# A change to a kernel

A Trainium2 kernel in raw Bass. Each change is traced through the code before it is run; then its result is given, and at the end why.

## The inputs

From the reference program:

~~~python
kernel_name = 'mk_audio_tower_d1_tok_audfeat1024_r4_6f4d16'
~~~

The reference program's inputs, by name, type and shape:

~~~text
x: float32 [8, 750, 256]
L0_tok_conv_w: float32 [256, 256, 2]
L0_tok_conv_b: float32 [256]
L0_tok_ln_gamma: float32 [256]
L0_tok_ln_beta: float32 [256]
L0_attn_Wq: float32 [1024, 256]
L0_attn_Wk: float32 [256, 256]
L0_attn_Wv: float32 [256, 256]
L0_attn_Wo: float32 [256, 1024]
L0_ffn_wg1: float32 [256, 64]
L0_ffn_bg1: float32 [64]
L0_ffn_wg2: float32 [64, 8]
L0_ffn_w_in: float32 [8, 256, 512]
L0_ffn_w_out: float32 [8, 512, 256]
~~~

## The kernel

This version passes the check below. Parts that the changes do not touch are left out, as marked.

~~~python
import concourse.bass as bass
from concourse import mybir
from contextlib import ExitStack
F32 = mybir.dt.float32
F32R = mybir.dt.float32r
I32 = mybir.dt.int32
U32 = mybir.dt.uint32
ALU = mybir.AluOpType
ACT = mybir.ActivationFunctionType
AX = mybir.AxisListType
BATCHES, FRAMES, DM = 8, 750, 256
SEQ = FRAMES // 2
P = 128
TT = -(-SEQ // P)
LAST = SEQ - (TT - 1) * P
QW = SEQ + SEQ % 2
TOK = BATCHES * SEQ
HEADS, KV, HD = 16, 4, 64
PAIRS = HEADS // 2
# ... lines 20 to 23 left out
EXPERTS, HID, TOPK, GATE = 8, 512, 2, 64
CAP = TOK + P
ROW = DM + 2
FT = (TOK * TOPK + EXPERTS * (P - 1)) // P
NOWHERE = EXPERTS * CAP
# ... lines 29 to 35 stand in the diff
assert REG == 2 * W1 and REG <= 512
LAG = 2
NP_ = 4
LATE_PAIRS = {1: PAIRS - 2, 4: PAIRS - 1}
LOWER, UPPER = slice(0, 64), slice(64, 128)
NR = 4
# ... lines 42 to 47 stand in the diff
WO = ["w0", "w1", "w2"]
XT = ["xt0", "xt1", "xt2"]
CV = ["cv0", "cv1", "cv2"]
X2T = ["x2t0", "x2t1"]
XNT = ["xnt0", "xnt1"]
RK = ["tri", "tot"]
def jobs_of(back, front, attention=True):
# ... lines 55 to 67 left out
class Turn:
    def __init__(self, b):
        self.b = b
        self.attention = not (isinstance(b, int) and b in (-1, BATCHES))
# ... lines 72 to 80 left out
            names, self.base = jobs_of(True, self.front), b * PER_TURN
        start = 0 if not isinstance(self.base, int) else self.base % 3
# ... lines 83 to 88 stand in the diff
    def upto(self, name):
        return self.base + (self.local[name] - FIRST_JOB + 1)
# ... lines 91 to 104 left out
def sent(b):
    return b * (16 * TOPK * TT)
class Link:
    def __init__(self, sem, engine):
        self.sem, self.engine, self.n = sem, engine, 0
# ... lines 110 to 113 left out
def build(nc, x, conv_w, conv_b, gamma, beta, wq, wk, wv, wo, wg1, bg1, wg2, w_in, w_out, xs, ys, rs_dram, out):
    ctx = ExitStack()
    with ctx:
        def sem(name):
            return ctx.enter_context(nc.semaphore(name))
        def sb(stack, name, shape, dt=F32):
            return stack.enter_context(nc.sbuf_tensor(name, shape, dt))
        keep = ctx
# ... lines 122 to 152 left out
        carry = sb(keep, "carry", [P, TT + 1, EXPERTS])
        carry0 = sb(keep, "carry0", [P, EXPERTS])
# ... lines 155 to 161 left out
        padi = sb(keep, "padi", [1, EXPERTS], I32)
        cntf = sb(keep, "cntf", [P, EXPERTS])
# ... lines 164 to 176 stand in the diff
        past = sb(keep, "past", [1, FT])
        rowh = sb(keep, "rowh", [1, FT])
        table = sb(keep, "table", [1, 2, FT], I32)
        pad_rows = sb(keep, "pad_rows", [P, ROW])
        tick_dve = sb(keep, "tick_dve", [1, 1])
# ... lines 182 to 187 stand in the diff
        gamma_b = sb(early, "gamma_b", [P, DM])
        beta_b = sb(early, "beta_b", [P, DM])
        xth = sb(early, "xth", [P, TT, 2 * DM], F32R)
# ... lines 191 to 196 stand in the diff
        rstd1 = sb(early, "rstd1", [P, TT])
# ... lines 198 to 231 stand in the diff
        act_h = sb(late, "act_h", [P, 2, HID])
# ... lines 233 to 240 stand in the diff
        S_BANK, O_BANK, G_BANK = 0, 3, 5
# ... lines 242 to 249 left out
        filled = sem("filled")
        drained = sem("drained")
# ... lines 252 to 256 left out
        pv_done = sem("pv_done")
# ... lines 258 to 262 left out
        normed = sem("normed")
# ... lines 264 to 267 left out
        h1_ready = sem("h1_ready")
# ... lines 269 to 277 left out
        scattered = sem("scattered")
        dve_link = sem("dve_link")
        pool_link = sem("pool_link")
        pad_ready = sem("pad_ready")
# ... lines 282 to 288 stand in the diff
        fx_filled = sem("fx_filled")
# ... lines 290 to 297 left out
        fy_done = sem("fy_done")
# ... lines 299 to 301 left out
        fin_ready = sem("fin_ready")
# ... lines 303 to 313 stand in the diff
        @block.sync
        def _(sp):
# ... lines 316 to 327 left out
            for i, w in enumerate((wk, wv)):
                at = ST_KV + i * 2 * KV * HD
# ... lines 330 to 347 left out
            def spread_recip(n, slot):
# ... lines 349 to 351 left out
                sp.wait_ge(rsums_out, (n + 1) * 16)
# ... lines 353 to 358 stand in the diff
                    if p == 0 and not (isinstance(b, int) and b == 0):
                        spread_recip(n - 1, (p - 1) % NR)
                    spread_sums(n, p % NR)
                    if p > 0:
# ... lines 363 to 405 stand in the diff
            for b in range(BATCHES):
# ... lines 407 to 409 left out
                sp.dma_start(fin_in[0:LAST, b, TT - 1, :],
                             ys[b * SEQ + (TT - 1) * P:(b + 1) * SEQ, :]).then_inc(fin_loaded[b], 16)
        @block.gpsimd
        def _(pool):
            g = nc.gpsimd
            link = Link(pool_link, pool)
            def tick(before):
                pool.wait_ge(ticked, before + 1)
                g.tensor_tensor(tick_pool[:, :], eps_c[0:1, 0:1], eps_c[0:1, 0:1], ALU.add).then_inc(ticked, 1)
# ... lines 419 to 473 left out
            def front_affine(b):
# ... lines 475 to 477 left out
                g.tensor_tensor(h_batch(b), xsum[:, :, :],
                                beta_b[:, :].unsqueeze(1).to_broadcast([P, TT, DM]),
                                ALU.add).then_inc(h1_ready, 1)
            def front(b):
# ... lines 482 to 491 stand in the diff
                            out=xs, out_offset=bass.IndirectOffsetOnAxis(ap=slot[:, t, k:k + 1], axis=0),
                            in_=payload[:, k, t, :], in_offset=None,
                            bounds_check=EXPERTS * CAP - 1, oob_is_err=False).then_inc(scattered, 16)
            def divide(n, p):
                slot = p % NR
                pool.wait_ge(recip_in[slot], recip_uses(n, p) * 32)
                for half in range(2):
                    rows = slice(64 * half, 64 * half + 64)
# ... lines 500 to 542 left out
            turn(Turn(BATCHES - 1))
# ... lines 544 to 561 stand in the diff
            F = ACT.Copy
            for src, dst in ((conv_b, bias2), (gamma, gamma_b), (beta, beta_b)):
                act.dma_start(dst[:, :], src.partition_broadcast(P)).then_inc(consts_in, 16)
# ... lines 565 to 592 left out
            def turn(tn):
# ... lines 594 to 606 left out
                for p in range(PAIRS):
# ... lines 608 to 627 left out
                    if p == 4 and tn.back:
                        copy_rows(b - 1)
                    if p == 5 and tn.back:
# ... lines 631 to 636 stand in the diff
            def gate(tn):
                act.wait_ge(filled, tn.upto("g"))
                s.activation(gate_t[:, :], general(tn, "g", TT * P)[0:GATE, :], ACT.Gelu,
                             bias=bg1_sb[:, 0:1]).then_inc(gate_ready, 1)
# ... lines 641 to 661 stand in the diff
            def gelu(n, u):
                act.wait_ge(fh_filled, n + 1)
                s.activation(act_h[:, u % 2, :], ps[:, 2 + u % 2, :], ACT.Gelu).then_inc(gelued, 1)
            def ft_high(n, u):
                for half, cols in enumerate(HALVES):
                    act.wait_ge(ft_filled, n * 2 + (half + 1))
                    s.activation(fhh[:, u % 2, cols], ps[:, 4 + half, 0:HID // 2], F).then_inc(ft_hi, 1)
# ... lines 669 to 674 stand in the diff
                    if more or u + 2 < UNROLL:
                        fx_high(j + 2, u + 2)
# ... lines 677 to 683 stand in the diff
                act.wait_ge(fin_ready, b + 1)
# ... lines 685 to 690 left out
        def _(dve):
            v = nc.vector
            link = Link(dve_link, dve)
            def tick():
                return v.memset(tick_dve[:, :], 0.0)
# ... lines 696 to 741 left out
            def residual(tn, b):
                for t in range(TT):
                    dve.wait_ge(filled, tn.upto(WO[t]))
                    v.tensor_tensor(h_tile(b, t), general(tn, WO[t], DM), h_tile(b, t), ALU.add
                                    ).then_inc(drained, 1)
                dve.wait_ge(drained, tn.upto(WO[TT - 1]))
                moments(lambda t: h_tile(b, t), mv3, 2, stats3)
            def back_xn(b):
                if not isinstance(b, int) or b > 0:
                    dve.wait_ge(scattered, sent(b))
                norm(lambda t: payload[:, 0, t, 0:DM], lambda t: h_tile(b, t), mv3, rstd3, 2, b + 1, xn2_ready)
            def x2t_copy(tn):
                for c in range(2):
                    dve.wait_ge(filled, tn.upto(X2T[c]))
                    v.tensor_copy(x2t[:, c, :], general(tn, X2T[c], TT * P)).then_inc(drained, 1)
            def shift(tn, b):
                dve.wait_ge(filled, tn.upto("l"))
                src = general(tn, "l", TT * EXPERTS).rearrange("p (t e) -> p t e", t=TT)
                link(v.tensor_reduce(mx[:, :, :], src, AX.X, ALU.max))
                v.tensor_tensor(shifted[:, :, :], src, mx[:, :, :].to_broadcast([P, TT, EXPERTS]),
                                ALU.subtract).then_inc(shift_ready, 1)
                dve.wait_ge(shift_ready, b + 1)
                tick().then_inc(drained, 2)
            def choose(b):
# ... lines 766 to 790 left out
            def slots(tn, b):
                dve.wait_ge(filled, tn.upto("tot"))
                tot = general(tn, "tot", TT * EXPERTS).rearrange("p (t e) -> p t e", t=TT)
                tri = general(tn, "tri", TT * EXPERTS).rearrange("p (t e) -> p t e", t=TT)
                for t in range(TT):
                    link(v.tensor_tensor(carry[:, t + 1, :], carry[:, t, :], tot[:, t, :], ALU.add))
                link(v.tensor_tensor(rank[:, :, :], carry[:, 0:TT, :], tri, ALU.add))
                tick().then_inc(drained, 2)
                v.tensor_tensor(pick0[:, :, :], hot0[:, :, :], rank[:, :, :], ALU.mult)
                v.tensor_copy(carry[:, 0, :], carry[:, TT, :])
                link(v.tensor_tensor(pick1[:, :, :], hot1[:, :, :], rank[:, :, :], ALU.mult))
                v.tensor_reduce(slotf[:, :, 0:1], pick0[:, :, :], AX.X, ALU.add)
                link(v.tensor_reduce(slotf[:, :, 1:2], pick1[:, :, :], AX.X, ALU.add))
                link(v.tensor_tensor(slotg[:, :, :], slotf[:, :, :], beyond[:, :, :], ALU.add))
                v.tensor_copy(slot[:, :, :], slotg[:, :, :]).then_inc(slots_ready, 1)
# ... lines 806 to 874 left out
            def turn(tn):
                b = tn.b
                qk_low(tn)
                for p in range(PAIRS):
# ... lines 879 to 897 left out
                        front_norm(b + 1)
# ... lines 899 to 904 stand in the diff
                        if tn.back:
# ... lines 906 to 908 left out
                    if p == 5 and tn.back:
                        shift(tn, b - 1)
                        choose(b - 1)
                    if p == 6 and tn.front:
# ... lines 913 to 975 stand in the diff
                                ALU.subtract).then_inc(fx_lo, 1)
            def ft_low(n, u):
                for half, cols in enumerate(HALVES):
                    dve.wait_ge(ft_hi, n * 2 + (half + 1))
                    v.tensor_tensor(fhl[:, u % 2, cols], ps[:, 4 + half, 0:HID // 2], fhh[:, u % 2, cols].bitcast(F32),
                                    ALU.subtract).then_inc(ft_lo, 1)
            def gated(n, u, reuse):
# ... lines 983 to 993 stand in the diff
                    gated(j, u, None if head and u < 3 else i * 32 + (16 * (u // 3)))
# ... lines 995 to 1001 stand in the diff
            dve.wait_ge(fin_clear, 1)
            for b in range(BATCHES):
# ... lines 1004 to 1006 left out
                v.tensor_tensor(o, o, h_batch(b), ALU.add).then_inc(fin_ready, 1)
        @block.tensor
        def _(pe):
# ... lines 1010 to 1015 stand in the diff
                    pe.wait_ge(drained, n - 2)
# ... lines 1017 to 1021 left out
            def transposes(tn):
                for t in range(TT):
                    claim(tn, XT[t])
                    dst = general(tn, XT[t])
# ... lines 1026 to 1081 left out
            def values(n, p):
                pe.wait_ge(masked, n + 1)
                buf = prob[:, p % NP_, :]
                for half in range(2):
# ... lines 1086 to 1088 left out
                    dst = ps[:, O_BANK + half, :]
# ... lines 1090 to 1093 left out
                    t_.matmul(dst[:, 2 * P:QW], vo[0:LAST, 2, g, :], r[0:LAST, W0:REG],
                              start=False, stop=True).then_inc(pv_done, 1)
            def output(tn, b):
                pe.wait_ge(normed, (b + 1) * PAIRS)
                for t in range(TT):
                    claim(tn, WO[t])
                    rows = P if t < TT - 1 else QW - t * P
                    for c in range(PAIRS):
# ... lines 1102 to 1107 stand in the diff
                    claim(tn, X2T[c])
                    dst = general(tn, X2T[c], TT * P)
                    for t in range(TT):
                        last = t_.transpose(dst[:, t * P:(t + 1) * P], payload[:, 0, t, c * P:(c + 1) * P],
                                            ident[:, :])
                    last.then_inc(filled, 1)
            def router_hidden(tn, b):
                claim(tn, "g")
                pe.wait_ge(drained, tn.upto(X2T[1]))
                for c in range(2):
                    last = t_.matmul(general(tn, "g", TT * P)[0:GATE, :], wg1_sb[:, c, :], x2t[:, c, :],
                                     start=(c == 0), stop=(c == 1))
                last.then_inc(filled, 1)
            def router_logits(tn, b):
                claim(tn, "l")
                pe.wait_ge(gate_ready, b + 1)
                for t in range(TT):
                    last = t_.matmul(general(tn, "l")[:, t * EXPERTS:(t + 1) * EXPERTS],
                                     gate_t[:, t * P:(t + 1) * P], wg2_sb[:, :], start=True, stop=True)
                last.then_inc(filled, 1)
            def counts(tn, b):
                pe.wait_ge(chosen_ready, b + 1)
                for name, m in (("tri", before_m), ("tot", ones_m)):
                    claim(tn, name)
                    t_.matmul(general(tn, name, TT * EXPERTS), m[:, :],
                              chosen[:, :, :].rearrange("p t e -> p (t e)"), start=True, stop=True
                              ).then_inc(filled, 1)
# ... lines 1135 to 1177 left out
            turns(pe.Fori, turn)
# ... lines 1179 to 1189 stand in the diff
                    pe.wait_ge(fx_lo, n - 1)
# ... lines 1191 to 1194 left out
            def up(n, u, e):
                pe.wait_ge(fx_lo, n + 1)
                if not isinstance(n, int) or n >= 2:
# ... lines 1198 to 1204 stand in the diff
                for half in range(2):
                    if not isinstance(n, int) or n >= 1:
                        pe.wait_ge(ft_lo, n * 2 + (half - 1))
                    for c in (2 * half, 2 * half + 1):
                        last = t_.transpose(ps[:, 4 + half, c % 2 * P:(c % 2 + 1) * P],
# ... lines 1210 to 1235 stand in the diff
                        up(j + 1, u + 1, after)
                    if more or u + 2 < UNROLL:
                        row_transposes(j + 2, u + 2, i if u + 2 < UNROLL else i + 1)
                    down(j, u, e)
                    e = after
            pe.wait_ge(table_ready, 1)
# ... lines 1242 to 1249 stand in the diff
def kernel(x, L0_tok_conv_w, L0_tok_conv_b, L0_tok_ln_gamma, L0_tok_ln_beta, L0_attn_Wq, L0_attn_Wk, L0_attn_Wv,
# ... lines 1251 to 1277 left out
    xs = nc.dram_tensor("expert_rows", (NOWHERE + P, ROW), F32).ap()
# ... lines 1279 to 1284 left out
~~~

## The check

Each version is built for the chip and then run in the instruction-level simulator with its race detector on. The run must end, and the outputs must be finite and agree with the reference within bounds. A version can fail by a data race, a semaphore race, a deadlock, NaN or inf, wrong values, a read of memory that it has not written, or a refusal by the build. The simulator fills memory that was never written with NaN and refuses most reads of bytes that still belong to an earlier tile.

## Change 1, to the kernel above

~~~diff
--- before.py
+++ after.py
@@ -29,7 +29,13 @@
 OFF = 1 << 20
 UNROLL = 6
 HALVES = (slice(0, HID // 2), slice(HID // 2, HID))
-EARLY_EXPERTS = 4
+LISTED = BATCHES - 2
+FIRST = 24
+REST = FT - FIRST
+EW = 4 * 2 * HID
+DURING = 4
+assert FIRST % UNROLL == 0 and FIRST > 2 * UNROLL
+assert P * FIRST + EXPERTS * (P - 1) <= LISTED * SEQ * TOPK
 assert FT % UNROLL == 0 and TT == 3 and SEQ <= WINDOW + P
 W0, W1, W2 = QW, QW - P, QW - 2 * P
 REG = W0 + W2
@@ -42,6 +48,9 @@
 SR = 8
 SW = QW // SR
 assert QW % SR == 0
+AT_TRANSPOSES, AT_HIDDEN, AT_LOGITS, AT_SLOTS = 2, 3, 4, 6
+SPLITS = [(e, half) for e in range(EXPERTS) for half in range(2)]
+SPLIT_FROM = 4
 EARLY_Q = 6
 QKV = ["k0", "k1"] + [f"q{j}" for j in range(EARLY_Q)] + ["v0", "v1", "v2"]
 LATE_QS = [f"q{j}" for j in range(EARLY_Q, PAIRS)]
@@ -83,6 +92,8 @@
         self.local = {name: k for k, name in enumerate(names)}
         self.bank_start = start
     def bank(self, name):
+        if not self.attention and self.b == BATCHES and name not in WO:
+            return 2
         return (self.bank_start + self.local[name]) % 3
     def before(self, name):
         return self.base + (self.local[name] - FIRST_JOB)
@@ -164,13 +175,15 @@
         cnti = sb(keep, "cnti", [P, EXPERTS], I32)
         cnts = sb(keep, "cnts", [P, EXPERTS], I32)
         tilesf = sb(keep, "tilesf", [P, EXPERTS])
+        starts = sb(keep, "starts", [P, EXPERTS])
+        done = sb(keep, "done", [P, EXPERTS])
+        onward = sb(keep, "onward", [P, EXPERTS])
         ends = sb(keep, "ends", [P, EXPERTS])
         lag_rows = sb(keep, "lag_rows", [P, EXPERTS])
         iota_j = sb(keep, "iota_j", [1, FT])
         tile_j = sb(keep, "tile_j", [1, FT])
         total1 = sb(keep, "total1", [1, 1])
         over = sb(keep, "over", [1, FT, EXPERTS])
-        overw = sb(keep, "overw", [1, FT, EXPERTS])
         expf = sb(keep, "expf", [1, FT])
         rowf = sb(keep, "rowf", [1, FT])
         rowg = sb(keep, "rowg", [1, FT])
@@ -182,6 +195,10 @@
         tick_pool = sb(keep, "tick_pool", [1, 1])
         eps_c = sb(keep, "eps_c", [P, TT])
         early = ExitStack()
+        qs = sb(early, "qs", [P, 2, PAIRS, QW], F32R)
+        kh = sb(early, "kh", [P, KV, TT * P], F32R)
+        kl = sb(early, "kl", [P, KV, TT * P], F32R)
+        scores_bytes = 4 * (2 * PAIRS * QW + 2 * KV * TT * P)
         x_sb = sb(early, "x_sb", [P, TT, 2 * DM])
         xsum = sb(early, "xsum", [P, TT, DM])
         bias2 = sb(early, "bias2", [P, DM])
@@ -191,6 +208,14 @@
         xtl = sb(early, "xtl", [P, TT, 2 * DM], F32R)
         y_sb = sb(early, "y_sb", [P, TT, DM])
         xn = y_sb
+        xnh = sb(early, "xnh", [P, 2, TT * P], F32R)
+        xnl = sb(early, "xnl", [P, 2, TT * P], F32R)
+        cwh = sb(early, "cwh", [P, 4, DM], F32R)
+        cwl = sb(early, "cwl", [P, 4, DM], F32R)
+        wqh = sb(early, "wqh", [P, 2, HEADS * HD], F32R)
+        wql = sb(early, "wql", [P, 2, HEADS * HD], F32R)
+        wkvh = sb(early, "wkvh", [P, 2, 2, KV * HD], F32R)
+        wkvl = sb(early, "wkvl", [P, 2, 2, KV * HD], F32R)
         stats = sb(early, "stats", [P, TT, 6])
         mv1 = sb(early, "mv1", [P, TT, 2])
         ve1 = sb(early, "ve1", [P, TT])
@@ -198,34 +223,21 @@
         mv2 = sb(early, "mv2", [P, TT, 2])
         ve2 = sb(early, "ve2", [P, TT])
         rstd2 = sb(early, "rstd2", [P, TT])
-        xnh = sb(early, "xnh", [P, 2, TT * P], F32R)
-        xnl = sb(early, "xnl", [P, 2, TT * P], F32R)
-        qs = sb(early, "qs", [P, 2, PAIRS, QW], F32R)
-        kh = sb(early, "kh", [P, KV, TT * P], F32R)
-        kl = sb(early, "kl", [P, KV, TT * P], F32R)
+        prob = sb(early, "prob", [P, NP_, 3 * REG])
         vo = sb(early, "vo", [P, TT, KV, P])
-        prob = sb(early, "prob", [P, NP_, 3 * REG])
+        causal = sb(early, "causal", [P, P])
+        win_causal = sb(early, "win_causal", [P, 2 * W2])
+        before_ring = (TT * 2 * DM + TT * DM + 3 * DM + 2 * TT * 2 * DM + TT * DM + 4 * TT * P + 8 * DM
+                       + 4 * HEADS * HD + 8 * KV * HD + NP_ * 3 * REG + TT * KV * P + P + 2 * W2 + TT * 14)
+        sb(early, "before_ring", [P, max(6 * EW - before_ring, 1)])
         ring = sb(early, "ring", [P, NR, 2, QW])
         sums = sb(early, "sums", [2 * SR, NR, SW])
         rsums = sb(early, "rsums", [2 * SR, NR, SW])
         recip = sb(early, "recip", [P, NR, QW])
         ot = sb(early, "ot", [P, PAIRS, QW])
-        cwh = sb(early, "cwh", [P, 4, DM], F32R)
-        cwl = sb(early, "cwl", [P, 4, DM], F32R)
-        wqh = sb(early, "wqh", [P, 2, HEADS * HD], F32R)
-        wql = sb(early, "wql", [P, 2, HEADS * HD], F32R)
-        wkvh = sb(early, "wkvh", [P, 2, 2, KV * HD], F32R)
-        wkvl = sb(early, "wkvl", [P, 2, 2, KV * HD], F32R)
         wo_sb = sb(early, "wo_sb", [P, PAIRS, DM])
-        causal = sb(early, "causal", [P, P])
-        win_causal = sb(early, "win_causal", [P, 2 * W2])
         early.close()
         late = ExitStack()
-        wih = sb(late, "wih", [P, EXPERTS * 2 * HID], F32R)
-        wil = sb(late, "wil", [P, EXPERTS * 2 * HID], F32R)
-        woh = sb(late, "woh", [P, EXPERTS * 4 * DM], F32R)
-        wol = sb(late, "wol", [P, EXPERTS * 4 * DM], F32R)
-        raw = sb(late, "raw", [P, 2, 2, 2 * HID])
         xt_rows = sb(late, "xt_rows", [P, UNROLL, ROW])
         fxh = sb(late, "fxh", [P, 2, 2 * P], F32R)
         fxl = sb(late, "fxl", [P, 2, 2 * P], F32R)
@@ -233,8 +245,13 @@
         fhh = sb(late, "fhh", [P, 2, HID], F32R)
         fhl = sb(late, "fhl", [P, 2, HID], F32R)
         y_rows = sb(late, "y_rows", [P, 3, DM])
+        work_bytes = 4 * (UNROLL * ROW + 4 * 2 * P + 6 * HID + 3 * DM)
+        assert work_bytes <= scores_bytes
+        sb(late, "behind_work", [P, (scores_bytes - work_bytes) // 4])
+        ew = sb(late, "ew", [P, EXPERTS * EW], F32R)
         late.close()
         final = ExitStack()
+        sb(final, "before_sums", [P, scores_bytes // 4])
         fin_in = sb(final, "fin_in", [P, BATCHES, TT, 2 * DM])
         final.close()
         ps = ctx.enter_context(nc.psum_tensor("ps", [P, 8, 512], F32))
@@ -282,7 +299,7 @@
         ticked = sem("ticked")
         pad_done = sem("pad_done")
         table_ready = sem("table_ready")
-        raw_in = [[sem(f"raw_in{i}{half}") for half in range(2)] for i in range(2)]
+        raw_in = [[sem(f"raw_in{e}_{half}") for half in range(2)] for e in range(EXPERTS)]
         exp_hi = sem("exp_hi")
         exp_lo = sem("exp_lo")
         rows_in = [sem(f"rows_in{i}") for i in range(UNROLL)]
@@ -303,11 +320,14 @@
         fin_stored = sem("fin_stored")
         block = ctx.enter_context(nc.Block())
         def general(turn, name, width=512):
-            return ps[:, G_BANK + turn.bank(name), 0:width]
+            at = 256 if not turn.attention and name == RK[1] else 0
+            return ps[:, G_BANK + turn.bank(name), at:min(at + width, 512)]
         def h_tile(b, t):
             return h_all[:, bass.ds((b * TT + t) * DM, DM)]
         def h_batch(b):
             return h_all[:, bass.ds(b * (TT * DM), TT * DM)].rearrange("p (t d) -> p t d", t=TT)
+        def weight(e, half, low):
+            return ew[:, e * EW + (2 * half + low) * 2 * HID:e * EW + (2 * half + low + 1) * 2 * HID]
         stage = prob[:, :, :].rearrange("p n c -> p (n c)")
         ST_CONV, ST_Q = 0, 4 * DM
         ST_KV = ST_Q + 2 * HEADS * HD
@@ -353,6 +373,13 @@
                 for half in range(2):
                     sp.dma_start(recip[64 * half:64 * half + 64, slot, :],
                                  rs_dram[slot, half, :].partition_broadcast(64)).then_inc(recip_in[slot], 16)
+            def load_expert(e, half):
+                if e == 0 and half == 0:
+                    sp.wait_ge(filled, Turn(BATCHES - 1).upto(LATE_QS[-1]))
+                    sp.wait_ge(h1_ready, BATCHES)
+                sp.dma_start(weight(e, half, 1).bitcast(F32).rearrange("p (c o) -> p c o", c=2 + 2 * half),
+                             (w_in, w_out)[half][e, :, :].rearrange("(c p) o -> p c o", p=P)
+                             ).then_inc(raw_in[e][half], 16)
             def turn_loads(b, load):
                 for p in range(PAIRS):
                     n = b * PAIRS + p
@@ -363,43 +390,43 @@
                         spread_recip(n - 1, (p - 1) % NR)
                     if p == 1 and load:
                         load()
+                    if isinstance(b, int) and b == BATCHES - 1:
+                        load_expert(*SPLITS[p])
             turn_loads(0, lambda: next_x(2))
             with sp.Fori(3, BATCHES) as loaded:
                 turn_loads(loaded - 2, lambda: next_x(loaded))
             turn_loads(BATCHES - 2, None)
             turn_loads(BATCHES - 1, None)
             spread_recip(BATCHES * PAIRS - 1, (PAIRS - 1) % NR)
-            last = Turn(BATCHES)
-            sp.wait_ge(filled, last.upto("w2"))
-            sp.wait_ge(drained, last.upto("w2"))
-            def load_expert(e):
-                for half, w in enumerate((w_in, w_out)):
-                    if e >= 2:
-                        sp.wait_ge(exp_lo, 2 * (e - 2) + half + 1)
-                    c = 2 if half == 0 else 4
-                    sp.dma_start(raw[:, e % 2, half, :].rearrange("p (c o) -> p c o", c=c),
-                                 w[e, :, :].rearrange("(c p) o -> p c o", p=P)).then_inc(raw_in[e % 2][half], 16)
-            for e in range(EARLY_EXPERTS):
-                load_expert(e)
-            sp.wait_ge(pad_ready, 1)
-            for e in range(EXPERTS):
-                row = sp.value_load(padi[0:1, e:e + 1], min_val=0, max_val=NOWHERE - P)
-                sp.dma_start(xs[bass.ds(row, P), :], pad_rows[:, :]).then_inc(pad_done, 16)
-            sp.wait_ge(table_ready, 1)
-            sp.wait_ge(pad_done, 16 * (EXPERTS + 1))
-            sp.wait_ge(scattered, sent(BATCHES))
             def load_rows(j, u, reuse):
                 row = sp.value_load(table[0:1, 1, bass.ds(j, 1)], min_val=0, max_val=NOWHERE)
                 if reuse is not None:
                     sp.wait_ge(y_out[u % 3], reuse)
                 sp.dma_start(xt_rows[:, u, :], xs[bass.ds(row, P), :]).then_inc(rows_in[u], 16)
+            def load_six(i):
+                for u in range(UNROLL):
+                    load_rows(i * UNROLL + u, u, i * 32 - 16 + 16 * (u // 3))
+            sp.wait_ge(pv_done, 2 * BATCHES * PAIRS)
+            for e, half in ((4, 0), (4, 1), (5, 0), (5, 1)):
+                load_expert(e, half)
+            sp.wait_ge(table_ready, 1)
+            sp.wait_ge(scattered, sent(LISTED))
             for u in range(UNROLL):
                 load_rows(u, u, None)
-            for e in range(EARLY_EXPERTS, EXPERTS):
-                load_expert(e)
-            with sp.Fori(1, FT // UNROLL) as i:
-                for u in range(UNROLL):
-                    load_rows(i * UNROLL + u, u, i * 32 - 16 + 16 * (u // 3))
+            sp.wait_ge(filled, Turn(BATCHES).upto("w2"))
+            for e, half in ((6, 0), (6, 1), (7, 0), (7, 1)):
+                load_expert(e, half)
+            with sp.Fori(1, FIRST // UNROLL) as i:
+                load_six(i)
+            sp.wait_ge(pad_ready, 1)
+            for e in range(EXPERTS):
+                row = sp.value_load(padi[0:1, e:e + 1], min_val=0, max_val=NOWHERE - P)
+                sp.dma_start(xs[bass.ds(row, P), :], pad_rows[:, :]).then_inc(pad_done, 16)
+            sp.wait_ge(table_ready, 2)
+            sp.wait_ge(pad_done, 16 * (EXPERTS + 1))
+            sp.wait_ge(scattered, sent(BATCHES))
+            with sp.Fori(FIRST // UNROLL, FT // UNROLL) as i:
+                load_six(i)
             sp.wait_ge(fin_clear, 1)
             for u in range(3):
                 sp.wait_ge(y_out[u], 16 * (FT // 3))
@@ -482,10 +509,10 @@
                 rstd(0, mv1, ve1, rstd1, b + 1)
                 front_affine(b)
                 rstd(1, mv2, ve2, rstd2, b + 1)
-            def dispatch(b):
+            def dispatch(b, tiles=0):
                 pool.wait_ge(slots_ready, b + 1)
                 pool.wait_ge(copy_ready, b + 1)
-                tick(b)
+                tick(b + tiles)
                 for t in range(TT):
                     for k in range(TOPK):
                         g.indirect_dma_start(
@@ -544,18 +571,22 @@
             late_divides(BATCHES - 1, lambda: None)
             dispatch(BATCHES - 2)
             rstd(2, mv3, ve3, rstd3, BATCHES)
-            dispatch(BATCHES - 1)
-            def scatter(j_done, u, fresh):
+            def scatter(j_done, u):
                 pool.wait_ge(fy_done, j_done)
-                tick(j_done + (BATCHES - 1))
+                last_dispatched = not isinstance(j_done, int) or j_done > AT_SLOTS + 1
+                tick(j_done + (BATCHES - 1 if last_dispatched else BATCHES - 2))
                 g.indirect_dma_start(
                     out=ys.rearrange("t (k d) -> (t k) d", k=TOPK),
                     out_offset=bass.IndirectOffsetOnAxis(ap=xt_rows[:, u, DM:DM + 1].bitcast(I32), axis=0),
                     in_=y_rows[:, u % 3, :], in_offset=None,
                     bounds_check=TOPK * TOK - 1, oob_is_err=False).then_inc(y_out[u % 3], 16)
-            with pool.Fori(0, FT // UNROLL) as i:
+            for j in range(2 * UNROLL):
+                if j == AT_SLOTS + 1:
+                    dispatch(BATCHES - 1, AT_SLOTS + 1)
+                scatter(j + 1, j % UNROLL)
+            with pool.Fori(2, FT // UNROLL) as i:
                 for u in range(UNROLL):
-                    scatter(i * UNROLL + (u + 1), u, False)
+                    scatter(i * UNROLL + (u + 1), u)
         @block.scalar
         def _(act):
             s = nc.scalar
@@ -631,6 +662,8 @@
                         router_exp(b - 1)
                     if p == 6 and tn.front:
                         xnt_hi(tn)
+                    if isinstance(b, int) and b == BATCHES - 1 and p >= SPLIT_FROM:
+                        expert_hi(*SPLITS[p - SPLIT_FROM])
             def copy_rows(b):
                 act.wait_ge(xn2_ready, b + 1)
                 s.activation(payload[:, 1, :, 0:DM], payload[:, 0, :, 0:DM], F).then_inc(copy_ready, 1)
@@ -641,21 +674,22 @@
             def router_exp(b):
                 act.wait_ge(shift_ready, b + 1)
                 s.activation(expd[:, :, :], shifted[:, :, :], ACT.Exp).then_inc(expd_ready, 1)
+            def expert_hi(e, half):
+                act.wait_ge(raw_in[e][half], 16)
+                s.activation(weight(e, half, 0), weight(e, half, 1).bitcast(F32), F).then_inc(exp_hi, 1)
             turns(act.Fori, turn)
-            def expert_hi(e):
-                for half, dst in enumerate((wih, woh)):
-                    act.wait_ge(raw_in[e % 2][half], 16 * (e // 2 + 1))
-                    s.activation(dst[:, e * 1024:(e + 1) * 1024], raw[:, e % 2, half, :], F).then_inc(exp_hi, 1)
             last = Turn(BATCHES)
             for pair in (PAIRS - 2, PAIRS - 1):
                 raise_a((BATCHES - 1) * PAIRS + pair, pair)
-            expert_hi(0)
-            copy_rows(BATCHES - 1)
-            expert_hi(1)
-            gate(last)
-            router_exp(BATCHES - 1)
-            for e in range(2, EXPERTS):
-                expert_hi(e)
+            for e, half in SPLITS[PAIRS - SPLIT_FROM:]:
+                expert_hi(e, half)
+            def beside(j):
+                if j == AT_TRANSPOSES:
+                    copy_rows(BATCHES - 1)
+                if j == AT_HIDDEN:
+                    gate(last)
+                if j == AT_LOGITS + 1:
+                    router_exp(BATCHES - 1)
             def fx_high(n, u):
                 act.wait_ge(fx_filled, n + 1)
                 s.activation(fxh[:, u % 2, :], ps[:, u % 2, 0:2 * P], F).then_inc(fx_hi, 1)
@@ -669,6 +703,8 @@
             def six(base, more):
                 for u in range(UNROLL):
                     j = base + u
+                    if isinstance(j, int):
+                        beside(j)
                     ft_high(j, u)
                     if more or u + 1 < UNROLL:
                         gelu(j + 1, u + 1)
@@ -677,7 +713,9 @@
             fx_high(0, 0)
             fx_high(1, 1)
             gelu(0, 0)
-            with act.Fori(0, FT // UNROLL - 1) as i:
+            six(0, True)
+            six(UNROLL, True)
+            with act.Fori(2, FT // UNROLL - 1) as i:
                 six(i * UNROLL, True)
             six(FT - UNROLL, False)
             for b in range(BATCHES):
@@ -899,6 +937,8 @@
                     if p == 2:
                         if tn.front:
                             front_moments(b + 1)
+                        if isinstance(b, int) and b == BATCHES - 1:
+                            first_table()
                         if tn.back:
                             residual(tn, b - 1)
                     if p == 3:
@@ -913,63 +953,102 @@
                         xnt_lo(tn, hi_count(b, PAIRS + 5))
                     if p > LAG:
                         invert(n - LAG - 1, p - LAG - 1)
-            def expert_lo(e):
-                for half, (dst, high) in enumerate(((wil, wih), (wol, woh))):
-                    dve.wait_ge(exp_hi, 2 * e + half + 1)
-                    v.tensor_tensor(dst[:, e * 1024:(e + 1) * 1024], raw[:, e % 2, half, :],
-                                    high[:, e * 1024:(e + 1) * 1024].bitcast(F32), ALU.subtract
-                                    ).then_inc(exp_lo, 1)
+                    if isinstance(b, int) and b == BATCHES - 1 and p >= SPLIT_FROM:
+                        expert_lo(*SPLITS[p - SPLIT_FROM])
+            def expert_lo(e, half):
+                dve.wait_ge(exp_hi, 2 * e + half + 1)
+                v.tensor_tensor(weight(e, half, 1), weight(e, half, 1).bitcast(F32),
+                                weight(e, half, 0).bitcast(F32), ALU.subtract).then_inc(exp_lo, 1)
+            def prefix(tiles):
+                link(v.tensor_copy(ends[:, 0:1], tiles[:, 0:1]))
+                for e in range(1, EXPERTS):
+                    link(v.tensor_tensor(ends[:, e:e + 1], ends[:, e - 1:e], tiles[:, e:e + 1], ALU.add))
+            def whole_tiles(extra):
+                link(v.tensor_tensor(cntf[:, :], carry[:, 0, :], carry0[:, :], ALU.subtract))
+                link(v.tensor_scalar(cntf[:, :], cntf[:, :], float(extra), None, ALU.add))
+                link(v.tensor_copy(cnti[:, :], cntf[:, :]))
+                link(v.tensor_scalar(cnts[:, :], cnti[:, :], 7, None, ALU.logical_shift_right))
+                link(v.tensor_copy(tilesf[:, :], cnts[:, :]))
+                link(v.tensor_scalar(lag_rows[:, :], tilesf[:, :], float(-P), float(CAP), ALU.mult, ALU.add))
+            def rows_of_tiles(n):
+                link(v.tensor_tensor(over[:, 0:n, :], ends[0:1, :].unsqueeze(1).to_broadcast([1, n, EXPERTS]),
+                                     tile_j[:, 0:n].unsqueeze(2).to_broadcast([1, n, EXPERTS]), ALU.is_le))
+                link(v.tensor_reduce(expf[:, 0:n], over[:, 0:n, :], AX.X, ALU.add))
+                link(v.tensor_tensor(over[:, 0:n, :], over[:, 0:n, :],
+                                     lag_rows[0:1, :].unsqueeze(1).to_broadcast([1, n, EXPERTS]), ALU.mult))
+                link(v.tensor_reduce(rowf[:, 0:n], over[:, 0:n, :], AX.X, ALU.add))
+                link(v.scalar_tensor_tensor(rowg[:, 0:n], tile_j[:, 0:n], float(P), rowf[:, 0:n],
+                                            ALU.mult, ALU.add))
+            def first_table():
+                whole_tiles(0)
+                prefix(tilesf)
+                link(v.tensor_copy(tile_j[:, :], iota_j[:, :]))
+                rows_of_tiles(FIRST)
+                v.tensor_copy(table[:, 0, 0:FIRST], expf[:, 0:FIRST])
+                link(v.tensor_tensor(starts[:, :], ends[:, :], tilesf[:, :], ALU.subtract))
+                v.tensor_scalar(starts[:, :], starts[:, :], float(FIRST), None, ALU.min)
+                link(v.tensor_scalar(ends[:, :], ends[:, :], float(FIRST), None, ALU.min))
+                link(v.tensor_tensor(done[:, :], ends[:, :], starts[:, :], ALU.subtract))
+                v.memset(onward[:, :], 0.0)
+                link(v.tensor_copy(table[:, 1, 0:FIRST], rowg[:, 0:FIRST]))
+                v.tensor_tensor(onward[:, 0:EXPERTS - 1], done[:, 1:EXPERTS], done[:, 0:EXPERTS - 1], ALU.subtract
+                                ).then_inc(table_ready, 1)
+                dve.wait_ge(table_ready, 1)
+            def second_table_lists():
+                v.tensor_copy(padi[:, :], carry[0:1, 0, :]).then_inc(pad_ready, 1)
+                whole_tiles(P - 1)
+                link(v.tensor_tensor(tilesf[:, :], tilesf[:, :], done[:, :], ALU.subtract))
+                v.scalar_tensor_tensor(lag_rows[:, :], done[:, :], float(P), lag_rows[:, :], ALU.mult, ALU.add)
+                prefix(tilesf)
+                link(v.scalar_tensor_tensor(lag_rows[:, :], onward[:, :], float(P), lag_rows[:, :],
+                                            ALU.mult, ALU.add))
+                link(v.tensor_scalar(total1[:, :], ends[0:1, EXPERTS - 1:EXPERTS], -1.0, None, ALU.add))
+            def second_table():
+                v.tensor_scalar(past[:, 0:REST], iota_j[:, 0:REST], total1[:, 0:1], None, ALU.is_gt)
+                link(v.tensor_scalar(tile_j[:, 0:REST], iota_j[:, 0:REST], total1[:, 0:1], None, ALU.min))
+                rows_of_tiles(REST)
+                v.tensor_copy(table[:, 0, FIRST:FT], expf[:, 0:REST])
+                link(v.tensor_scalar(rowf[:, 0:1], done[0:1, 0:1], float(P), None, ALU.mult))
+                link(v.tensor_scalar(rowg[:, 0:REST], rowg[:, 0:REST], rowf[:, 0:1], None, ALU.add))
+                link(v.scalar_tensor_tensor(rowh[:, 0:REST], past[:, 0:REST], float(NOWHERE), rowg[:, 0:REST],
+                                            ALU.mult, ALU.add))
+                link(v.tensor_scalar(rowh[:, 0:REST], rowh[:, 0:REST], float(NOWHERE), None, ALU.min))
+                v.tensor_copy(table[:, 1, FIRST:FT], rowh[:, 0:REST]).then_inc(table_ready, 1)
             turn(Turn(0))
+            before = link.n
             turn(Turn(1))
             start = link.n
+            assert start - before == LINKS, (start, before, LINKS)
             with dve.Fori(2, BATCHES - 1) as b:
                 link.n = (b - 2) * LINKS + start
                 turn(Turn(b))
             link.n = start + LINKS * (BATCHES - 3)
-            before_last = link.n
             turn(Turn(BATCHES - 1))
-            assert link.n - before_last == LINKS - 2, (link.n, before_last, LINKS)
             last_turn = Turn(BATCHES)
             last_pair = BATCHES * PAIRS - 1
             raise_b(last_pair - 1, PAIRS - 2)
             raise_b(last_pair, PAIRS - 1)
             for back in (2, 1, 0):
                 invert(last_pair - back, PAIRS - 1 - back)
+            for e, half in SPLITS[PAIRS - SPLIT_FROM:-4]:
+                expert_lo(e, half)
             residual(last_turn, BATCHES - 1)
             back_xn(BATCHES - 1)
-            expert_lo(0)
-            x2t_copy(last_turn)
-            expert_lo(1)
-            shift(last_turn, BATCHES - 1)
-            choose(BATCHES - 1)
-            slots(last_turn, BATCHES - 1)
-            v.tensor_tensor(cntf[:, :], carry[:, 0, :], carry0[:, :], ALU.subtract)
-            v.tensor_copy(padi[:, :], carry[0:1, 0, :]).then_inc(pad_ready, 1)
-            dve.wait_ge(pad_ready, 1)
-            link(v.tensor_scalar(cntf[:, :], cntf[:, :], float(P - 1), None, ALU.add))
-            link(v.tensor_copy(cnti[:, :], cntf[:, :]))
-            link(v.tensor_scalar(cnts[:, :], cnti[:, :], 7, None, ALU.logical_shift_right))
-            link(v.tensor_copy(tilesf[:, :], cnts[:, :]))
-            v.tensor_scalar(lag_rows[:, :], tilesf[:, :], float(-P), float(CAP), ALU.mult, ALU.add)
-            link(v.tensor_copy(ends[:, 0:1], tilesf[:, 0:1]))
-            for e in range(1, EXPERTS):
-                link(v.tensor_tensor(ends[:, e:e + 1], ends[:, e - 1:e], tilesf[:, e:e + 1], ALU.add))
-            link(v.tensor_scalar(total1[:, :], ends[0:1, EXPERTS - 1:EXPERTS], -1.0, None, ALU.add))
-            v.tensor_scalar(past[:, :], iota_j[:, :], total1[:, 0:1], None, ALU.is_gt)
-            link(v.tensor_scalar(tile_j[:, :], iota_j[:, :], total1[:, 0:1], None, ALU.min))
-            link(v.tensor_tensor(over[:, :, :], ends[0:1, :].unsqueeze(1).to_broadcast([1, FT, EXPERTS]),
-                                 tile_j[:, :].unsqueeze(2).to_broadcast([1, FT, EXPERTS]), ALU.is_le))
-            v.tensor_reduce(expf[:, :], over[:, :, :], AX.X, ALU.add)
-            link(v.tensor_tensor(overw[:, :, :], over[:, :, :],
-                                 lag_rows[0:1, :].unsqueeze(1).to_broadcast([1, FT, EXPERTS]), ALU.mult))
-            link(v.tensor_reduce(rowf[:, :], overw[:, :, :], AX.X, ALU.add))
-            link(v.scalar_tensor_tensor(rowg[:, :], tile_j[:, :], float(P), rowf[:, :], ALU.mult, ALU.add))
-            v.tensor_copy(table[:, 0, :], expf[:, :])
-            link(v.scalar_tensor_tensor(rowh[:, :], past[:, :], float(NOWHERE), rowg[:, :], ALU.mult, ALU.add))
-            link(v.tensor_scalar(rowh[:, :], rowh[:, :], float(NOWHERE), None, ALU.min))
-            v.tensor_copy(table[:, 1, :], rowh[:, :]).then_inc(table_ready, 1)
-            for e in range(2, EXPERTS):
-                expert_lo(e)
+            for e, half in SPLITS[-4:]:
+                expert_lo(e, half)
+            def beside(j):
+                if j == AT_HIDDEN:
+                    x2t_copy(last_turn)
+                if j == AT_LOGITS:
+                    shift(last_turn, BATCHES - 1)
+                if j == AT_LOGITS + 1:
+                    choose(BATCHES - 1)
+                if j == AT_SLOTS:
+                    slots(last_turn, BATCHES - 1)
+                if j == AT_SLOTS + 1:
+                    second_table_lists()
+                if j == AT_SLOTS + 2:
+                    second_table()
             def fx_low(n, u):
                 dve.wait_ge(fx_hi, n + 1)
                 v.tensor_tensor(fxl[:, u % 2, :], ps[:, u % 2, 0:2 * P], fxh[:, u % 2, :].bitcast(F32),
@@ -983,11 +1062,13 @@
                 if reuse is not None:
                     dve.wait_ge(y_out[u % 3], reuse)
                 dve.wait_ge(fy_filled, n + 1)
-                v.tensor_scalar(y_rows[:, u % 3, :], ps[:, 6 + u % 2, 0:DM], xt_rows[:, u % UNROLL, DM + 1:ROW],
+                v.tensor_scalar(y_rows[:, u % 3, :], ps[:, 6, 0:DM], xt_rows[:, u % UNROLL, DM + 1:ROW],
                                 None, ALU.mult).then_inc(fy_done, 1)
             def six(i, base, head, more):
                 for u in range(UNROLL):
                     j = base + u
+                    if isinstance(j, int):
+                        beside(j)
                     ft_low(j, u)
                     if more or u + 2 < UNROLL:
                         fx_low(j + 2, u + 2)
@@ -995,7 +1076,8 @@
             fx_low(0, 0)
             fx_low(1, 1)
             six(0, 0, True, True)
-            with dve.Fori(1, FT // UNROLL - 1) as i:
+            six(1, UNROLL, False, True)
+            with dve.Fori(2, FT // UNROLL - 1) as i:
                 six(i, i * UNROLL, False, True)
             six(FT // UNROLL - 1, FT - UNROLL, False, False)
             v.memset(fin_in[:, :, TT - 1, :], 0.0).then_inc(fin_clear, 1)
@@ -1010,6 +1092,10 @@
             t_ = nc.tensor
             def claim(tn, name):
                 n = tn.before(name)
+                if isinstance(n, int) and not tn.attention and tn.b == BATCHES and name not in WO:
+                    if name not in ("l", "tot"):
+                        pe.wait_ge(drained, n)
+                    return
                 if not isinstance(n, int):
                     pe.wait_ge(drained, n - 2)
                 elif n >= 3:
@@ -1102,6 +1188,18 @@
                         last = t_.matmul(general(tn, WO[t], DM)[0:rows, :], ot[:, c, t * P:t * P + rows],
                                          wo_sb[:, c, :], start=(c == 0), stop=(c == PAIRS - 1))
                     last.then_inc(filled, 1)
+            def last_output(tn):
+                for pairs in ((0, 1, 2, 3), (4, 5), (6, 7)):
+                    pe.wait_ge(normed, (BATCHES - 1) * PAIRS + (pairs[-1] + 1))
+                    for t in range(TT):
+                        if pairs[0] == 0:
+                            claim(tn, WO[t])
+                        rows = P if t < TT - 1 else QW - t * P
+                        for c in pairs:
+                            last = t_.matmul(general(tn, WO[t], DM)[0:rows, :], ot[:, c, t * P:t * P + rows],
+                                             wo_sb[:, c, :], start=(c == 0), stop=(c == PAIRS - 1))
+                        if pairs[-1] == PAIRS - 1:
+                            last.then_inc(filled, 1)
             def x2_transposes(tn, b):
                 pe.wait_ge(xn2_ready, b + 1)
                 for c in range(2):
@@ -1179,11 +1277,7 @@
             last_turn = Turn(BATCHES)
             for pair in (PAIRS - 2, PAIRS - 1):
                 values((BATCHES - 1) * PAIRS + pair, pair)
-            output(last_turn, BATCHES - 1)
-            x2_transposes(last_turn, BATCHES - 1)
-            router_hidden(last_turn, BATCHES - 1)
-            router_logits(last_turn, BATCHES - 1)
-            counts(last_turn, BATCHES - 1)
+            last_output(last_turn)
             def row_transposes(n, u, i):
                 pe.wait_ge(rows_in[u % UNROLL], (i + 1) * 16)
                 if not isinstance(n, int) or n >= 2:
@@ -1198,7 +1292,7 @@
                     pe.wait_ge(gelued, n - 1)
                 three(ps[:, 2 + u % 2, :],
                       [(fxh[:, u % 2, c * P:(c + 1) * P], fxl[:, u % 2, c * P:(c + 1) * P],
-                        wih[:, bass.ds(e * 1024 + c * HID, HID)], wil[:, bass.ds(e * 1024 + c * HID, HID)])
+                        ew[:, bass.ds(e * EW + c * HID, HID)], ew[:, bass.ds(e * EW + (2 + c) * HID, HID)])
                        for c in range(2)]).then_inc(fh_filled, 1)
             def h_transposes(n, u):
                 pe.wait_ge(gelued, n + 1)
@@ -1210,26 +1304,38 @@
                                             act_h[:, u % 2, c * P:(c + 1) * P], ident[:, :])
                     last.then_inc(ft_filled, 1)
             def down(n, u, e):
-                if not isinstance(n, int) or n >= 2:
-                    pe.wait_ge(fy_done, n - 1)
-                dst = ps[:, 6 + u % 2, 0:DM]
+                if not isinstance(n, int) or n >= 1:
+                    pe.wait_ge(fy_done, n)
+                dst = ps[:, 6, 0:DM]
                 for half in range(2):
                     pe.wait_ge(ft_lo, n * 2 + (half + 1))
                     for c in (2 * half, 2 * half + 1):
                         cols = slice(c * P, (c + 1) * P)
-                        at = bass.ds(e * 1024 + c * DM, DM)
-                        t_.matmul(dst, fhh[:, u % 2, cols], woh[:, at], start=(c == 0), stop=False)
-                        t_.matmul(dst, fhh[:, u % 2, cols], wol[:, at], start=False, stop=False)
-                        last = t_.matmul(dst, fhl[:, u % 2, cols], woh[:, at], start=False, stop=(c == 3))
+                        high = ew[:, bass.ds(e * EW + 4 * HID + c * DM, DM)]
+                        low = ew[:, bass.ds(e * EW + 6 * HID + c * DM, DM)]
+                        t_.matmul(dst, fhh[:, u % 2, cols], high, start=(c == 0), stop=False)
+                        t_.matmul(dst, fhh[:, u % 2, cols], low, start=False, stop=False)
+                        last = t_.matmul(dst, fhl[:, u % 2, cols], high, start=False, stop=(c == 3))
                 last.then_inc(fy_filled, 1)
             def expert_of(j):
                 e = pe.value_load(table[0:1, 0, bass.ds(j, 1)], min_val=0, max_val=EXPERTS - 1)
                 pe.wait_ge(exp_lo, e * 2 + 2)
                 return e
+            def beside(j):
+                if j == AT_TRANSPOSES:
+                    x2_transposes(last_turn, BATCHES - 1)
+                if j == AT_HIDDEN:
+                    router_hidden(last_turn, BATCHES - 1)
+                if j == AT_LOGITS:
+                    router_logits(last_turn, BATCHES - 1)
+                if j == AT_SLOTS:
+                    counts(last_turn, BATCHES - 1)
             def six(i, base, more):
                 e = expert_of(base)
                 for u in range(UNROLL):
                     j = base + u
+                    if isinstance(j, int):
+                        beside(j)
                     h_transposes(j, u)
                     if more or u + 1 < UNROLL:
                         after = expert_of(j + 1)
@@ -1242,8 +1348,11 @@
             row_transposes(0, 0, 0)
             row_transposes(1, 1, 0)
             up(0, 0, expert_of(0))
+            pe.wait_ge(drained, last_turn.upto("w2"))
             six(0, 0, True)
-            with pe.Fori(1, FT // UNROLL - 1) as i:
+            six(1, UNROLL, True)
+            pe.wait_ge(table_ready, 2)
+            with pe.Fori(2, FT // UNROLL - 1) as i:
                 six(i, i * UNROLL, True)
             six(FT // UNROLL - 1, FT - UNROLL, False)
 LINKS = 19
~~~

### Trace

1. The diff in order.
   - Constants: LISTED=6, FIRST=24, REST=FT-24, EW=4096; AT_TRANSPOSES=2, AT_HIDDEN=3, AT_LOGITS=4, AT_SLOTS=6; SPLITS.
   - `bank()` gives 2 for every last-turn job outside WO; `general` puts "tot" at column 256.
   - Keep: starts, done, onward added; overw gone.
   - Early tensors reordered, with a `before_ring` pad ahead of ring; late now has work buffers, a pad and `ew`; final is shifted.
   - `raw_in` becomes one semaphore per expert half.
   - SP: weights loaded during turn 7, table in two parts, pads later.
   - Pool: dispatch(7) sits between scatters 6 and 7.
   - ACT, DVE and PE: `beside(j)` places the last router jobs inside static tiles 0..11; the tables are split; fy uses bank 6 only.
   - PE: new `claim` branch, `last_output`, weight indices into `ew`, waits on `drained` w2 and table_ready 2.

2. Space and overlay. QW=376, REG=496. scores = 4*(6016+3072) = 36352 B. work = 4*(1548+1024+3072+768) = 25648 B, which fits. The `before_ring` sum is 1536+768+768+3072+768+1536+2048+4096+2048+5952+1536+128+240+42 = 24538 floats against 6*4096 = 24576, so the pad is 38 and ring starts no earlier than expert 6. Late needs 36352+131072 = 167424 B and early about 174432 B. Early grows by only the pad, while keep loses 1728 B and gains 96 B. Closed.

3. Weight indices. `weight(e,half,low)` starts at (2*half+low)*1024. `up` reads high at c*512 and low at (2+c)*512; `down` reads high at 2048+c*256 and low at 3072+c*256. These match. The in-place DVE subtraction waits exp_hi 2e+half+1, and ACT produces halves in SPLITS order, so the counts match.

4. When may experts 0..3 land? They cover x_sb through part of wkvl. The first load waits for `filled` of the last late q in turn 7 and `h1_ready` 8. Experts 4 and 5 reach prob and vo, and wait `pv_done` 2*8*8. Experts 6 and 7 reach ring, ot and wo_sb, and wait `filled` of w2. Could SP blocking at p=0 stall attention? PE makes q7 at p=1. Pair 0's sums are spread before the block, and DVE's invert of pair 1 comes at the end of its p=4. The printed lines show no cycle; the pool turn body is left out.

5. First table. `whole_tiles(0)` is linked at each step, and carry[:,0] holds batches 0..5. 128*24+1016 = 4088 ≤ 4500, so 24 whole tiles exist. In the second table, lag = CAP-P*T+P*done+P*onward, plus done[0]*P, which gives row e*CAP+(done_e+k)*P. Same-engine reads follow links. The `scattered` wait sent(6) cannot be met by dispatch(6) increments, because dispatch(6) needs copy_ready 7, which follows back_xn(6)'s wait for sent(6).

6. Ticks. After dispatch(6) the next `tick` argument is 7. Scatter j_done=1 uses 1+6=7, and j_done=7 uses 13. dispatch(7,7) uses 14 and j_done=8 uses 8+7=15. The sequence is consistent.

7. PSUM. fx uses 0,1, fh 2,3, ft 4,5, fy 6, general 7. w0..w2 cover banks 5..7, and `pe.wait_ge(drained, last_turn.upto("w2"))` stands before six(0). `down` waits fy_done n, which suits the single bank. With one bank for the router jobs, each job but "tot", which has its own columns beside "tri", must wait for the previous one to be read, so the waits need tracing.

8. Trace of `x2_transposes` at PE j=2. `beside(2)` runs before `h_transposes(2)`. For c=0, `claim(tn, "x2t0")` waits drained ≥ before(x2t0). If the jobs run w0,w1,w2,x2t0,x2t1, that is upto(w2), already reached. The transposes finish and filled rises by one. For c=1 the new branch runs: name "x2t1" is neither in WO nor in ("l","tot"), so `pe.wait_ge(drained, n)` applies with n = before(x2t1) = upto(x2t1)-1. Jobs are filled in PE order, so that is upto(x2t0): x2t0 must be drained.

9. Who increments drained for x2t0? Only `v.tensor_copy(x2t[:, c, :], ...).then_inc(drained, 1)` in `x2t_copy`. Its last-turn call is in DVE `beside`, at `if j == AT_HIDDEN`, so j=3. Could another increment fill the count? In the last turn, residual gives w0..w2 only; shift's `tick().then_inc(drained, 2)` is at j=4 and slots' is at j=6. None is earlier.

10. Can DVE reach j=3 while PE waits at j=2? DVE at j=2 issues `ft_low(2)`, which waits ft_hi ≥ 2*2+1 = 5. ACT's `ft_high(2)` waits ft_filled ≥ 5. PE's `h_transposes(2)` supplies that, and it stands after `beside(2)`. The Trainium skill describes each engine's stream as its own, with cross-engine order only through semaphores, and a wait in PE's stream holds its later matmuls. The cycle is PE(claim x2t1) → DVE(x2t_copy at 3) → DVE ft_low(2) → ACT ft_high(2) → PE h_transposes(2) → PE claim.

11. Was the old order immune? Before, PE used three rotating banks: x2t1 waited only for a job three back, and DVE ran x2t_copy directly with no expert tile ahead of it. The change removes both escapes, the first by `return 2`.

12. Neighbouring jobs. "g" at PE j=3 waits drained upto(x2t1), and DVE's x2t_copy runs in `beside(3)` before ft_low(3): fine. "l" at 4 relies on gate_ready, ACT `beside(3)`: fine. "tri" at 6 needs shift's tick from DVE j=4: fine. dispatch(7) needs slots_ready 8 from DVE j=6, with copy_ready from ACT j=2: fine. Only the two transposes placed in one slot close a cycle.

13. Later SP order. load_six(3) needs y_out up to tile 17, and PE needs only rows up to 19 for it, so no second cycle appears. DRAM row reads and dispatch(6)/(7) writes touch disjoint rows, since the first 24 tiles lie below the carries of batch 5.

14. Weighing. The cycle in step 10 does not depend on timing: with fixed in-order streams, every schedule stops in tile 2 before any output exists. No certain race or wrong value is found ahead of it. The forecast is a deadlock with PE waiting on `drained`.

Verdict before the run: it deadlocks (chance of passing: 4 in 100).

### Result

The version deadlocked.

~~~text
DeadlockException: Deadlock detected!
simulate(): machine quiescent with 32 timeline(s) still parked — deadlock:
  core 0 I-1309: parked on SemWait { wait: SyncWait { sync_type: semaphore, id: 189, ant_name: Some("fy_done"), wait_mode: sem_ge_imm, wait_value: Some(3), wait_reg: None }, receive_overhead_ns: 8 }
  core 0 I-2096: parked on SemWait { wait: SyncWait { sync_type: semaphore, id: 185, ant_name: Some("ft_filled"), wait_mode: sem_ge_imm, wait_value: Some(5), wait_reg: None }, receive_overhead_ns: 8 }
  core 0 I-3612: parked on SemWait { wait: SyncWait { sync_type: semaphore, id: 186, ant_name: Some("ft_hi"), wait_mode: sem_ge_imm, wait_value: Some(5), wait_reg: None }, receive_overhead_ns: 7 }
[cut]
~~~

## Trying a fix

Step 10 found it. ACT's ft_high(2) is parked on ft_filled 5, DVE's ft_low(2) on ft_hi 5 and Pool's third scatter on fy_done 3; PE's line is likely among the cut ones. The x2t0 copy must stand before ft_low(2), so x2t_copy moves to AT_TRANSPOSES.

~~~diff
--- before.py
+++ after.py
@@ -1038,5 +1038,5 @@
                 expert_lo(e, half)
             def beside(j):
-                if j == AT_HIDDEN:
+                if j == AT_TRANSPOSES:
                     x2t_copy(last_turn)
                 if j == AT_LOGITS:
~~~

DVE reaches tile 2 using only PE's work through down(1), then alternates with PE: x2t0 filled, copied, x2t1 filled, copied. The order of drained increments and the link count stay the same. The later router jobs each find their producer in the same or an earlier tile. What remains is what the deadlock hid: the split table, rows of xs read beside dispatches, and the shared bank 7. By the printed arithmetic these hold. Chance of passing: 80 in 100.

The patched version passed the check.

The pass confirms that the cycle of step 10 is gone and that nothing it hid fails this check; the patched version was not run on a chip. The patch cures the fault: DVE now alternates with PE inside tile 2. PE waits in tile 2 for the x2t0 copy before its second transposes, and DVE's `ft_low(2)` stands behind both copies.

## Why change 1 failed

The deciding rule is in the code: on in-order streams joined by semaphores, the copy that frees a bank must be issued ahead of any wait that depends on work behind the claim of that bank. The Trainium skill's architecture page describes the same separate streams, so a chip would hang too (not run). Before the change, three rotating banks and a router tail clear of expert tiles protected these lines.

The trace in hindsight. The forecast was right. Steps 8 to 10 decided it, and they hold.

Step 4 (attention turn, late q) and the job order in step 8 rested partly on left-out lines. The parked tile-2 waits show that the last attention turn was passed. The patched version's pass supports the table arithmetic, the overlay and the tick order, on the simulator only.

To carry over. When jobs that rotated over several banks are put on one bank and interleaved into another pipeline, check for each job that the copy which drains the previous one is issued on its engine before any wait that depends on work behind the new claim.
